# A change to a kernel

A Trainium2 kernel in Tile for eight cores. Each change is traced through the code before it is run; then its result is given, and at the end why.

## The inputs

From the reference program:

~~~python
kernel_name = 'mk_hybrid_d1_jaxref_r8_c45269'
~~~

The reference program's inputs, by name, type and shape, before any split over the cores:

~~~text
L0_attn_a_x: bfloat16 [4, 512, 128]
L0_attn_a_W: bfloat16 [400, 128]
L0_attn_b_Wi: bfloat16 [128, 128]
L0_attn_b_Wf: bfloat16 [128, 128]
L0_attn_b_Wg: bfloat16 [128, 128]
L0_attn_b_conv_i: bfloat16 [128, 4]
L0_attn_b_conv_f: bfloat16 [128, 4]
L0_attn_b_g_norm_weight: bfloat16 [128]
L0_attn_b_Wo: bfloat16 [128, 128]
L0_ffn_gate_w: bfloat16 [8, 128]
L0_ffn_expert_bias: bfloat16 [8]
L0_ffn_w1: bfloat16 [8, 128, 352]
L0_ffn_w2: bfloat16 [8, 352, 128]
L0_ffn_w3: bfloat16 [8, 128, 352]
~~~

## The kernel

This version passes the check below.

~~~python
import numpy as np
import ml_dtypes
from contextlib import ExitStack
import concourse.bass as bass
import concourse.tile as tile
from concourse import mybir
BF, F16, F32 = mybir.dt.bfloat16, mybir.dt.float16, mybir.dt.float32
U32, I32 = mybir.dt.uint32, mybir.dt.int32
A = mybir.AluOpType
AF = mybir.ActivationFunctionType
AX = mybir.AxisListType
PSUM = bass.MemoryType.PSUM
GROUP = [list(range(8))]
EPS = 1e-7
LN_EPS = 1e-5
MAX_F = float(np.exp(72.0))
MAX_RS = 4.0
MIN_NORM, MAX_NORM = 1e-5, 1e37
def input_shard_spec():
    return {"L0_attn_a_x": (("core_a", "core_b"), None, None)}
def _consts():
    i = np.arange(128)
    u, s = i[:, None], i[None, :]
    ident = np.eye(128)
    cen = np.eye(128) - 1.0 / 128
    m1 = ((u > 63) & (u <= s)).astype(float) - ((u <= 63) & (u > s)).astype(float)
    h = np.repeat((i > 63).astype(float)[:, None], 128, 1)
    return np.concatenate([ident, cen, -m1, h, np.ones((128, 128))], 1).astype(ml_dtypes.bfloat16)
def _parity():
    out = []
    for p in range(2):
        u = np.arange(128)[:, None]
        tok = 2 * np.arange(64)[None, :] + p
        pref = (u <= tok).astype(float)
        m1 = ((u > 63) & (u <= tok)).astype(float) - ((u <= 63) & (u > tok)).astype(float)
        h = np.repeat((u > 63).astype(float), 64, 1)
        one, z = np.ones((128, 64)), np.zeros((128, 64))
        out.append(np.concatenate([m1, h, z, m1, pref, one, z, pref], 1))
    return np.stack(out, 1).astype(ml_dtypes.bfloat16)
def _maskbits():
    u = np.arange(128)[:, None]
    out = np.full((128, 2, 198), 0x7FFFFFFF, np.uint32)
    low = np.full((128, 2, 2), MIN_NORM, np.float32)
    low[0, 0, 0] = 3e-8
    out[:, :, 196:198] = low.view(np.uint32)
    for p in range(2):
        tok = 2 * np.arange(64)[None, :] + p
        out[:, p, 0:64] = np.where(u <= tok, 0x7FFFFFFF, 0)
        out[:, p, 128:192] = (u == tok).astype(np.float32).view(np.uint32)
        for j in range(4):
            out[:, p, 192 + j] = ((np.arange(128) // 8) % 4 == j).astype(np.float32).view(np.uint32)
    return out
def _slow():
    u, j = np.arange(128)[:, None], np.arange(768)[None, :]
    tri = (np.arange(128)[None, :] >= u).astype(float)
    hm = (u // 8 == np.arange(16)[None, :]).astype(float)
    tab = np.concatenate([np.zeros((128, 384)), tri, np.ones((128, 384)), hm], 1).astype(ml_dtypes.bfloat16)
    msk = np.stack([np.where(j - 256 <= 2 * u + p, 0.0, -1e30) for p in range(2)]).astype(ml_dtypes.bfloat16)
    return tab, msk
def kernel(tc, ins, outs):
    nc = tc.nc
    g = {k[3:]: v for k, v in ins.items()}
    x_d, out = g["attn_a_x"], outs[0]
    V, S, G, T = nc.vector, nc.scalar, nc.gpsimd, nc.tensor
    cst_d = nc.inline_tensor(_consts(), name="cst_tab")
    par_d = nc.inline_tensor(_parity(), name="par_tab")
    mb_d = nc.inline_tensor(_maskbits(), name="mb_tab")
    slow_tab, slow_msk = _slow()
    st_d = nc.inline_tensor(slow_tab, name="slow_tab")
    sm_d = nc.inline_tensor(slow_msk, name="slow_msk")
    ET = mybir.EngineType
    with ExitStack() as ctx:
        ctx.enter_context(tc.manual_schedule(engines={ET.PE, ET.Activation, ET.DVE, ET.Pool, ET.SP}))
        cp = ctx.enter_context(tc.tile_pool(name="cp", bufs=1))
        us = ctx.enter_context(tc.tile_pool(name="us", bufs=4))
        fh = ctx.enter_context(tc.tile_pool(name="fh", bufs=3))
        ps = ctx.enter_context(tc.tile_pool(name="ps", bufs=1, space=PSUM))
        pre = [""]
        sb = lambda shape, dt, name: cp.tile(shape, dt, name=pre[0] + name)
        psS = lambda name: ps.tile([128, 512], F32, name=name, tag="S", bufs=4)
        psM = lambda name, shape=(128, 512), dt=F32: ps.tile(list(shape), dt, name=name, tag="M", bufs=1)
        psO = lambda name, shape=(128, 512), dt=F32: ps.tile(list(shape), dt, name=name, tag="O", bufs=3)
        cst = sb([128, 640], BF, "cst")
        S.dma_start(out=cst[:, 0:256], in_=cst_d[:, 0:256])
        w_n = sb([100, 4, 128], BF, "w_n")
        nc.sync.dma_start(out=w_n[:], in_=g["attn_a_W"].rearrange("(p k) c -> p k c", k=4))
        xn = sb([128, 4, 128], BF, "xn")
        nc.sync.dma_start(out=xn[:], in_=x_d[0].rearrange("(k p) c -> p k c", p=128))
        junk = sb([128, 512], BF, "junk")
        V.memset(junk[:], 0.0)
        S.preload_act_table_set("natural_log_exp_and_others")
        def warm(n, dst=None):
            if dst is None:
                dst = psS("warm")[:]
            for _ in range(n):
                T.matmul(dst, junk[:, 0:128], junk[:, 0:dst.shape[-1]], start=True, stop=True)
        warm(6)
        pid = nc.partition_id()
        par_i = pid % 2
        mb2 = sb([128, 2, 198], U32, "mb2")
        nc.sync.dma_start(out=mb2[:], in_=mb_d[:])
        nc.sync.dma_start(out=cst[:, 256:640], in_=cst_d[:, 256:640])
        par2 = sb([128, 2, 512], BF, "par2")
        nc.sync.dma_start(out=par2[:], in_=par_d[:])
        gw_n = sb([8, 128], BF, "gw_n")
        nc.sync.dma_start(out=gw_n[:], in_=g["ffn_gate_w"][:, :])
        xo = sb([128, 2, 128], BF, "xo")
        nc.sync.dma_start(out=xo[:], in_=x_d[0].rearrange("(t i q) c -> q i t c", t=2, q=2)[bass.ds(par_i, 1)].rearrange("o i t c -> (o i) t c"))
        ebias = sb([128, 8], BF, "ebias")
        nc.sync.dma_start(out=ebias[:], in_=g["ffn_expert_bias"].rearrange("(o e) -> o e", o=1).broadcast_to([128, 8]))
        w1t = sb([128, 8, 384], BF, "w1t")
        w3t = sb([128, 8, 384], BF, "w3t")
        w2t = sb([128, 8, 3, 128], BF, "w2t")
        nc.sync.dma_start(out=w1t[:, :, 0:352], in_=g["ffn_w1"].rearrange("e d f -> d e f"))
        nc.sync.dma_start(out=w3t[:, :, 0:352], in_=g["ffn_w3"].rearrange("e d f -> d e f"))
        hw = {}
        for nm in ["Wf", "Wi", "Wg", "Wo"]:
            hw[nm] = sb([128, 128], BF, "h" + nm)
            nc.sync.dma_start(out=hw[nm][:], in_=g["attn_b_" + nm][:, :])
        cb = {}
        for nm in ["conv_f", "conv_i"]:
            cb[nm] = sb([128, 128, 4], BF, "cb" + nm)
            nc.sync.dma_start(out=cb[nm][:], in_=g["attn_b_" + nm].rearrange("(o d) k -> o d k", o=1).broadcast_to([128, 128, 4]))
        gnw = sb([128, 1], BF, "gnw")
        nc.sync.dma_start(out=gnw[:], in_=g["attn_b_g_norm_weight"].rearrange("(d o) -> d o", o=1))
        for c in range(3):
            n = 128 if c < 2 else 96
            nc.sync.dma_start(out=w2t[0:n, :, c, :], in_=g["ffn_w2"][:, c * 128:c * 128 + n, :].rearrange("e f d -> f e d"))
        ident, CEN, M1N, HH, ONE = (cst[:, 128 * k:128 * k + 128] for k in range(5))
        one_col = sb([128, 1], F32, "one_col")
        eps_ln = sb([128, 1], F32, "eps_ln")
        mhalf = sb([128, 1], F32, "mhalf")
        one32 = sb([128, 128], F32, "one32")
        KTq = sb([128, 4, 512], F16, "KTq")
        G.memset(KTq[:], 0.0)
        V.memset(one_col[:], 1.0)
        V.memset(eps_ln[:], LN_EPS)
        V.memset(mhalf[:], -0.5)
        V.memset(one32[:], 1.0)
        P1 = sb([128, 16, 128], F16, "P1")
        P5 = sb([128, 16, 128], F16, "P5")
        G.memset(P1[:, :, 0:64], 0.0)
        G.memset(P5[:, :, 0:64], 0.0)
        G.memset(w1t[:, :, 352:384], 0.0)
        G.memset(w3t[:, :, 352:384], 0.0)
        G.memset(w2t[96:128, :, 2, :], 0.0)
        EO = sb([128, 2, 258], F16, "EO")
        G.memset(EO[:, :, 0:2], 0.0)
        def vabs(o, i):
            V.tensor_scalar(out=o.bitcast(U32), in0=i.bitcast(U32), scalar1=0x7FFFFFFF, scalar2=None, op0=A.bitwise_and)
        wps = psM("wps", (128, 4, 128), BF)
        for k in range(4):
            T.transpose(wps[:, k, 0:100], w_n[:, k, :], ident[0:100, 0:100])
        WT = sb([128, 400], BF, "WT")
        S.copy(out=WT[:].rearrange("c (p k) -> c k p", k=4), in_=wps[:, :, 0:100])
        xps = psO("xps", (128, 512), BF)
        for k in range(4):
            T.transpose(xps[:, k * 128:(k + 1) * 128], xn[:, k, :], ident)
        st = sb([128, 4, 6], F32, "st")
        mv = sb([128, 4, 2], F32, "mv")
        rs = sb([128, 4], F32, "rs")
        for k in range(4):
            V.bn_stats(out=st[:, k, :], in_=xn[:, k, :])
        for k in range(4):
            V.bn_aggr(out=mv[:, k, :], in_=st[:, k, :])
        xT = sb([128, 512], BF, "xT")
        V.tensor_copy(out=xT[:], in_=xps[:])
        wc = psS("wc")
        T.matmul(wc[:, 0:400], CEN, WT[:], start=True, stop=True)
        Wh = sb([128, 400], BF, "Wh")
        Wl = sb([128, 400], BF, "Wl")
        S.copy(out=Wh[:], in_=wc[:, 0:400])
        S.activation(out=rs[:], in_=mv[:, :, 1], func=AF.Ln, bias=eps_ln[:])
        S.activation(out=rs[:], in_=rs[:], func=AF.Exp, scale=-0.5)
        tab = sb([128, 198], U32, "tab")
        V.tensor_scalar(out=tab[:], in0=mb2[:, bass.ds(par_i, 1), :].rearrange("p o f -> p (o f)"), scalar1=0x7FFFFFFF,
                        scalar2=None, op0=A.bitwise_and)
        mA = tab[:, 0:128]
        own = tab[:, 128:192].bitcast(F32)
        mq = tab[:, 192:196].bitcast(F32)
        low = tab[:, 196:198].bitcast(F32)
        dgr = sb([128, 4, 64], F32, "dgr")
        V.tensor_tensor(out=dgr[:], in0=own.unsqueeze(1).broadcast_to([128, 4, 64]),
                        in1=rs[:].unsqueeze(2).broadcast_to([128, 4, 64]), op=A.mult)
        V.tensor_tensor(out=Wl[:], in0=wc[:, 0:400], in1=Wh[:], op=A.subtract)
        prs = sb([128, 512], BF, "prs")
        G.tensor_copy(out=prs[:], in_=par2[:, bass.ds(par_i, 1), :].rearrange("p o f -> p (o f)"))
        DA, DB, PA, PB = (prs[:, 128 * k:128 * k + 128] for k in range(4))
        kps, qps, rps = psS("kps"), psS("qps"), psM("rps")
        xqT = xT[:].rearrange("c (i q) -> c q i", q=2)[:, bass.ds(par_i, 1), :].rearrange("c o i -> c (o i)")
        T.matmul(qps[:, 0:256], Wh[:, 0:128], xqT, start=True, stop=False)
        T.matmul(kps[:], Wh[:, 128:256], xT[:], start=True, stop=False)
        gwT = sb([128, 8], F32, "gwT")
        gp = psO("gwp", (128, 8), BF)
        T.transpose(gp[:], gw_n[:], ident[0:8, 0:8])
        gb = sb([128, 8], BF, "gb")
        S.copy(out=gb[:], in_=gp[:])
        gc = psO("gwc", (128, 8))
        T.matmul(gc[:], CEN, gb[:], start=True, stop=True)
        S.copy(out=gwT[:], in_=gc[:])
        T.matmul(rps[:, 0:256], one32[:], dgr[:].rearrange("p a b -> p (a b)"), start=True, stop=True)
        T.matmul(qps[:, 0:256], Wl[:, 0:128], xqT, start=False, stop=True)
        T.matmul(kps[:], Wl[:, 128:256], xT[:], start=False, stop=True)
        rr = sb([128, 256], F32, "rr")
        S.copy(out=rr[:], in_=rps[:, 0:256])
        for q in (0, 1, 2, 3):
            S.copy(out=KTq[32 * q:32 * q + 32, q, :], in_=kps[32 * q:32 * q + 32, :])
        QT = sb([128, 4, 256], F16, "QT")
        Qs = sb([128, 256], F16, "Qs")
        V.tensor_tensor(out=Qs[:], in0=qps[:, 0:256], in1=rr[:], op=A.mult)
        for j in range(4):
            V.tensor_scalar(out=QT[:, j, :], in0=Qs[:], scalar1=mq[:, j:j + 1], scalar2=None, op0=A.mult)
        es = sb([128, 4], F32, "es")
        rs2 = sb([128, 4], F32, "rs2")
        rs3 = sb([128, 4], F32, "rs3")
        G.tensor_tensor(out=rs2[:], in0=rs[:], in1=rs[:], op=A.mult)
        G.tensor_tensor(out=rs3[:], in0=rs2[:], in1=rs[:], op=A.mult)
        V.reciprocal(out=es[:], in_=rs[:])
        G.tensor_scalar(out=es[:], in0=es[:], scalar1=EPS, scalar2=None, op0=A.mult)
        vg = [psO("vg%d" % i, (128, 2, 256)) for i in range(2)]
        for k in range(4):
            o = vg[k // 2][:, k % 2, 0:144]
            T.matmul(o, xT[:, k * 128:(k + 1) * 128], Wh[:, 256:400], start=True, stop=False)
            T.matmul(o, xT[:, k * 128:(k + 1) * 128], Wl[:, 256:400], start=False, stop=True)
        z = sb([128, 4, 16], F32, "z")
        az = sb([128, 4, 16], F32, "az")
        lg = sb([128, 4, 16], F32, "lg")
        lh = sb([128, 4, 16], BF, "lh")
        ll = sb([128, 4, 16], BF, "ll")
        fx = sb([128, 160], F32, "fx")
        f2 = fx[:, 0:64].rearrange("p (k h) -> p k h", k=4)
        e2 = fx[:, 64:160].rearrange("p (c h) -> p c h", c=6)
        Vf = sb([128, 4, 16, 9], F32, "Vf")
        Vh = sb([128, 4, 16, 9], BF, "Vh")
        Vl = sb([128, 4, 16, 9], BF, "Vl")
        f2r = sb([128, 4, 16], F32, "f2r")
        ok = sb([128, 64], F32, "ok")
        okn = sb([128, 2, 2, 16], F32, "okn")
        okr = sb([128, 4], F32, "okr")
        okm = sb([128, 2], BF, "okm")
        def fold(n):
            G.tensor_tensor(out=ok[:, 0:n // 2], in0=ok[:, 0:n // 2], in1=ok[:, n // 2:n], op=A.mult)
        def ok_exponents():
            G.tensor_scalar(out=ok[:], in0=fx[:, 0:64], scalar1=MAX_F, scalar2=None, op0=A.is_le)
            G.tensor_scalar(out=okr[:], in0=rs[:], scalar1=MAX_RS, scalar2=None, op0=A.is_le)
            fold(64)
            fold(32)
        def ok_norms(t, norm):
            G.tensor_scalar(out=okn[:, t, 0], in0=norm, scalar1=MAX_NORM, scalar2=None, op0=A.is_le)
            G.tensor_scalar(out=okn[:, t, 1], in0=norm, scalar1=low[:, t:t + 1], scalar2=None, op0=A.is_ge)
            for b in range(2):
                G.tensor_tensor(out=ok[:, 0:16], in0=ok[:, 0:16], in1=okn[:, t, b], op=A.mult)
        def ok_sum(o):
            fold(16)
            fold(8)
            G.tensor_tensor(out=ok[:, 0:4], in0=ok[:, 0:4], in1=okr[:], op=A.mult)
            G.tensor_tensor(out=okm[:], in0=ok[:, 0:2], in1=ok[:, 2:4], op=A.mult)
            T.matmul(o, ONE, okm[:], start=True, stop=True)
        def values():
            for i in range(2):
                V.tensor_tensor(out=z[:, 2 * i:2 * i + 2], in0=vg[i][:, :, 128:144],
                                in1=rs[:, 2 * i:2 * i + 2].unsqueeze(2).broadcast_to([128, 2, 16]), op=A.mult)
            vabs(az[:], z[:])
            S.activation(out=az[:], in_=az[:], func=AF.Exp, scale=-1.0)
            S.activation(out=az[:], in_=az[:], func=AF.Ln, bias=one_col[:])
            yield
            V.scalar_tensor_tensor(out=lh[:], in0=z[:], scalar=0.0, in1=az[:], op0=A.min, op1=A.subtract)
            V.scalar_tensor_tensor(out=lg[:], in0=z[:], scalar=0.0, in1=az[:], op0=A.min, op1=A.subtract)
            V.tensor_tensor(out=ll[:], in0=lg[:], in1=lh[:], op=A.subtract)
            yield
            fe = psM("fe")
            T.matmul(fe[:, 0:64], M1N, lh[:].rearrange("p a b -> p (a b)"), start=True, stop=False)
            T.matmul(fe[:, 0:64], M1N, ll[:].rearrange("p a b -> p (a b)"), start=False, stop=True)
            combos = [[(DA, 0), (PB, 1)], [(DB, 1)],
                      [(HH, 0), (ONE, 1), (PA, 2), (PB, 3)], [(HH, 1), (PA, 2), (PB, 3)], [(DA, 2), (PB, 3)], [(DB, 3)]]
            for ci, cl in enumerate(combos):
                mm = [(m, l[:, k, :]) for (m, k) in cl for l in (lh, ll)]
                for n_, (m, r) in enumerate(mm):
                    T.matmul(fe[:, 64 + 16 * ci:80 + 16 * ci], m, r, start=(n_ == 0), stop=(n_ == len(mm) - 1))
            S.activation(out=fx[:], in_=fe[:, 0:160], func=AF.Exp)
            yield
            V.tensor_tensor(out=f2r[:], in0=f2, in1=rs3[:].unsqueeze(2).broadcast_to([128, 4, 16]), op=A.mult)
            G.tensor_tensor(out=Vf[:, :, :, 8], in0=f2, in1=rs2[:].unsqueeze(2).broadcast_to([128, 4, 16]), op=A.mult)
            for i in range(2):
                for k in (2 * i, 2 * i + 1):
                    V.tensor_tensor(out=Vf[:, k, :, 0:8], in0=vg[i][:, k % 2, 0:128].rearrange("p (h d) -> p h d", d=8),
                                    in1=f2r[:, k, :].unsqueeze(2).broadcast_to([128, 16, 8]), op=A.mult)
                V.tensor_copy(out=Vh[:, 2 * i:2 * i + 2], in_=Vf[:, 2 * i:2 * i + 2])
                G.tensor_tensor(out=Vl[:, 2 * i:2 * i + 2], in0=Vf[:, 2 * i:2 * i + 2], in1=Vh[:, 2 * i:2 * i + 2], op=A.subtract)
            ok_exponents()
            yield
        Pt = [sb([128, 16, 128], F16, "P0"), P1] + [sb([128, 16, 128], F16, "P%d" % i) for i in (2, 3, 4)] + [P5]
        CB = [(0, 0, 128, True), (1, 64, 128, True), (0, 128, 256, False), (1, 128, 256, False),
              (2, 128, 256, True), (3, 192, 256, True)]
        O = {}
        ORDER = [(0, 0), (0, 1), (2, 0), (1, None), (2, 1), (3, 0), (3, 1), (4, 0), (4, 1), (5, None)]
        sc_t = {}
        def scores_pe(ci, h2):
            kb, c0, c1, masked = CB[ci]
            res = []
            for b in range(2):
                s_ = psS("s")
                qs = (2 * b, 2 * b + 1) if h2 is None else (2 * h2 + b,)
                n = 4 * (c1 - c0)
                for i, q in enumerate(qs):
                    T.matmul(s_[:, i * n:(i + 1) * n], KTq[:, q, kb * 128:(kb + 1) * 128], QT[:, :, c0:c1], start=True, stop=True)
                res.append(s_)
            return res
        us_t = {}
        def scores_abs(g_, b, eng="V"):
            kb, c0, c1, masked = CB[ORDER[g_][0]]
            n = c1 - c0
            nh = 512 // n
            if g_ not in us_t:
                us_t[g_] = us.tile([128, 1024], F32, name="u")
            ub, src = us_t[g_][:, 512 * b:512 * b + 512], sc_t[g_][b]
            if eng == "A":
                S.activation(out=ub, in_=src[:], func=AF.Abs)
            elif masked:
                m = mA[:, 0:n].unsqueeze(1).broadcast_to([128, nh, n])
                V.tensor_tensor(out=ub.rearrange("p (j n) -> p j n", n=n).bitcast(U32),
                                in0=src[:].rearrange("p (j n) -> p j n", n=n).bitcast(U32), in1=m, op=A.bitwise_and)
            else:
                vabs(ub, src[:])
        def scores_sq(g_, half=None):
            ci, h2 = ORDER[g_]
            kb, c0, c1, masked = CB[ci]
            n = c1 - c0
            h0, nh = (0, 16) if h2 is None else (8 * h2, 8)
            u = us_t[g_][:]
            if half is not None:
                nh //= 2
                h0 += half * nh
                u = u[:, 512 * half:512 * half + 512]
            S.activation(out=Pt[ci][:, h0:h0 + nh, 128 - n:128], in_=u.rearrange("p (h n) -> p h n", n=n),
                         func=AF.Square, bias=es[:, kb:kb + 1])
        def pv(g_, half=None):
            ci, h2 = ORDER[g_]
            kb = CB[ci][0]
            hs = list(range(16) if h2 is None else range(8 * h2, 8 * h2 + 8))
            if half is not None:
                hs = hs[half * len(hs) // 2:(half + 1) * len(hs) // 2]
            for h in hs:
                o = O[ci // 2][:, ci % 2, h * 9:h * 9 + 9]
                T.matmul(o, Pt[ci][:, h, :], Vh[:, kb, h, :], start=True, stop=False)
                T.matmul(o, Pt[ci][:, h, :], Vl[:, kb, h, :], start=False, stop=True)
        x1 = [sb([128, 128], F32, "x1_%d" % t) for t in range(2)]
        def combine(t):
            ow = []
            for i in ([0] if t == 0 else [1, 2]):
                o_ = sb([128, 2, 16, 9], F32, "Os%d" % i)
                V.tensor_tensor(out=o_[:].rearrange("p a h d -> p (a h) d"), in0=O[i][:].rearrange("p a (h d) -> p (a h) d", d=9),
                                in1=e2[:, 2 * i:2 * i + 2, :].rearrange("p a h -> p (a h)").unsqueeze(2).broadcast_to([128, 32, 9]), op=A.mult)
                V.tensor_tensor(out=o_[:, 0], in0=o_[:, 0], in1=o_[:, 1], op=A.add)
                ow.append(o_)
                yield
            o_ = ow[0]
            if t == 1:
                V.tensor_tensor(out=o_[:, 0], in0=o_[:, 0], in1=ow[1][:, 0], op=A.add)
            rn = sb([128, 16], F32, "rn%d" % t)
            y = sb([128, 16, 8], F32, "y%d" % t)
            V.reciprocal(out=rn[:], in_=o_[:, 0, :, 8])
            V.tensor_tensor(out=y[:], in0=o_[:, 0, :, 0:8], in1=rn[:].unsqueeze(2).broadcast_to([128, 16, 8]), op=A.mult)
            V.tensor_tensor(out=x1[t][:], in0=y[:].rearrange("p h d -> p (h d)"), in1=xo[:, t, :], op=A.add)
            ok_norms(t, o_[:, 0, :, 8])
            yield
        def slow_attention():
            tb = sb([128, 912], BF, "tb")
            mk = sb([128, 768], BF, "mk")
            nc.sync.dma_start(out=tb[:], in_=st_d[:])
            nc.sync.dma_start(out=mk[:], in_=sm_d[bass.ds(par_i, 1)].rearrange("o p f -> (o p) f"))
            tri = sb([128, 912], F32, "tri")
            V.tensor_copy(out=tri[:], in_=tb[:])
            xh = sb([128, 4, 128], F32, "xh")
            pt = psS("xhT")
            for k in range(4):
                V.tensor_scalar(out=xh[:, k, :], in0=xn[:, k, :], scalar1=mv[:, k, 0:1], scalar2=rs[:, k:k + 1], op0=A.subtract, op1=A.mult)
                T.transpose(pt[:, 128 * k:128 * k + 128], xh[:, k, :], id32[:])
            xhT = sb([128, 512], F32, "xhT")
            V.tensor_copy(out=xhT[:], in_=pt[:])
            W32 = sb([128, 400], F32, "W32")
            V.tensor_copy(out=W32[:], in_=WT[:])
            Q32, K32, V32 = sb([128, 256], F32, "Q32"), sb([128, 512], F32, "K32"), sb([128, 4, 128], F32, "V32")
            pq, pk, pv_ = psS("pq"), psS("pk"), psS("pv")
            T.matmul(pq[:, 0:256], W32[:, 0:128], xhT[:].rearrange("c (i q) -> c q i", q=2)[:, bass.ds(par_i, 1), :].rearrange("c o i -> c (o i)"),
                     start=True, stop=True)
            V.tensor_copy(out=Q32[:], in_=pq[:, 0:256])
            T.matmul(pk[:], W32[:, 128:256], xhT[:], start=True, stop=True)
            V.tensor_copy(out=K32[:], in_=pk[:])
            for k in range(4):
                T.matmul(pv_[:, 128 * k:128 * k + 128], xhT[:, 128 * k:128 * k + 128], W32[:, 256:384], start=True, stop=True)
            V.tensor_copy(out=V32[:].rearrange("p k c -> p (k c)"), in_=pv_[:])
            eps = sb([128, 1], F32, "eps")
            V.memset(eps[:], EPS)
            col = lambda nm: fh.tile([128, 1], F32, name="slow" + nm, bufs=2)
            for h in range(16):
                gl = us.tile([128, 4, 128], F32, name="gl", bufs=2)
                V.tensor_scalar(out=gl[:], in0=lg[:, :, h].unsqueeze(2).broadcast_to([128, 4, 128]), scalar1=-1.0, scalar2=None, op0=A.mult)
                pg = psO("pg")
                for k in range(4):
                    T.matmul(pg[:], gl[:, k, :], tri[:, 384 - 128 * k:896 - 128 * k], start=(k == 0), stop=(k == 3))
                for t in range(2):
                    nk = 256 * (t + 1)
                    qm = fh.tile([128, 128], F32, name="qm", bufs=2)
                    V.tensor_scalar(out=qm[:], in0=Q32[:, 128 * t:128 * t + 128], scalar1=tri[:, 896 + h:897 + h], scalar2=None, op0=A.mult)
                    ps_ = psS("slowS")
                    T.matmul(ps_[:, 0:nk], qm[:], K32[:, 0:nk], start=True, stop=True)
                    zt = us.tile([128, 512], F32, name="zt", bufs=2)
                    zz = zt[:, 0:nk]
                    vabs(zz, ps_[:, 0:nk])
                    S.activation(out=zz, in_=zz, func=AF.Ln, bias=eps[:])
                    V.scalar_tensor_tensor(out=zz, in0=zz, scalar=2.0, in1=pg[:, 0:nk], op0=A.mult, op1=A.add)
                    V.tensor_tensor(out=zz, in0=zz, in1=mk[:, 256 - 256 * t:512], op=A.add)
                    mx, sm = col("mx"), col("sm")
                    V.tensor_reduce(out=mx[:], in_=zz, axis=AX.X, op=A.max)
                    V.tensor_scalar(out=mx[:], in0=mx[:], scalar1=-1.0, scalar2=None, op0=A.mult)
                    S.activation(out=zz, in_=zz, func=AF.Exp, bias=mx[:])
                    V.tensor_reduce(out=sm[:], in_=zz, axis=AX.X, op=A.add)
                    V.reciprocal(out=sm[:], in_=sm[:])
                    pT = psS("slowT")
                    for k in range(nk // 128):
                        T.transpose(pT[:, 128 * k:128 * k + 128], zt[:, 128 * k:128 * k + 128], id32[:])
                    zT = us.tile([128, 512], F32, name="zT", bufs=2)
                    V.tensor_copy(out=zT[:, 0:nk], in_=pT[:, 0:nk])
                    po = psM("slowO", (128, 8))
                    for k in range(nk // 128):
                        T.matmul(po[:], zT[:, 128 * k:128 * k + 128], V32[:, k, 8 * h:8 * h + 8], start=(k == 0), stop=(k == nk // 128 - 1))
                    V.scalar_tensor_tensor(out=x1[t][:, 8 * h:8 * h + 8], in0=po[:], scalar=sm[:], in1=xo[:, t, 8 * h:8 * h + 8], op0=A.mult, op1=A.add)
        ebf = sb([128, 8], F32, "ebf")
        id32 = sb([128, 128], F32, "id32")
        id16 = sb([128, 128], F16, "id16")
        G.tensor_copy(out=ebf[:], in_=ebias[:])
        G.tensor_copy(out=id32[:], in_=ident)
        G.tensor_copy(out=id16[:], in_=ident)
        def rstd(x, nm):
            s6 = sb([128, 6], F32, nm + "s6")
            m2 = sb([128, 2], F32, nm + "m2")
            ve = sb([128, 1], F32, nm + "ve")
            r = sb([128, 1], F32, nm + "r")
            V.bn_stats(out=s6[:], in_=x)
            V.bn_aggr(out=m2[:], in_=s6[:])
            V.tensor_scalar(out=ve[:], in0=m2[:, 1:2], scalar1=LN_EPS, scalar2=None, op0=A.add)
            G.tensor_tensor(out=r[:], in0=ve[:], in1=mhalf[:], op=A.pow)
            return m2, r
        def prologue(x, nm, res):
            M = psM(nm + "M")
            T.transpose(M[:, 0:128], x[:], id32[:])
            xTr = sb([128, 128], F32, nm + "xT")
            S.copy(out=xTr[:], in_=M[:, 0:128])
            m2, r = rstd(x[:], nm)
            T.matmul(M[:, 128:136], xTr[:], gwT[:], start=True, stop=True)
            res.append(M)
            yield
            x16 = sb([128, 128], F16, nm + "x16")
            mx = sb([128, 1], F32, nm + "mx")
            V.tensor_reduce(out=mx[:], in_=M[:, 128:136], axis=AX.X, op=A.max)
            yield
            d = sb([128, 8], F32, nm + "d")
            ex = sb([128, 8], F32, nm + "ex")
            sm = sb([128, 1], F32, nm + "sm")
            V.tensor_scalar(out=d[:], in0=M[:, 128:136], scalar1=mx[:], scalar2=r[:], op0=A.subtract, op1=A.mult)
            if nm == "m0":
                S.activation(out=ex[:], in_=d[:], func=AF.Exp, accum_out=sm[:])
            else:
                th = sb([128, 8], F32, nm + "th")
                S.activation(out=th[:], in_=d[:], func=AF.Tanh, scale=0.5)
            V.tensor_scalar(out=x16[:], in0=x[:], scalar1=m2[:, 0:1], scalar2=r[:], op0=A.subtract, op1=A.mult)
            yield
            if nm != "m0":
                V.tensor_scalar(out=d[:], in0=th[:], scalar1=-1.0, scalar2=1.0, op0=A.mult, op1=A.add)
                V.reciprocal(out=d[:], in_=d[:])
                V.scalar_tensor_tensor(out=ex[:], in0=th[:], scalar=1.0, in1=d[:], op0=A.add, op1=A.mult, accum_out=sm[:])
            sbi = sb([128, 8], F32, nm + "sbi")
            m8 = sb([128, 8], F32, nm + "m8")
            ws = sb([128, 8], F32, nm + "ws")
            rsm = sb([128, 1], F32, nm + "rsm")
            V.scalar_tensor_tensor(out=sbi[:], in0=ebf[:], scalar=sm[:], in1=ex[:], op0=A.mult, op1=A.add)
            V.reciprocal(out=rsm[:], in_=sm[:])
            V.max(out=m8[:], in_=sbi[:])
            V.tensor_scalar(out=ex[:], in0=ex[:], scalar1=rsm[:], scalar2=None, op0=A.mult)
            V.scalar_tensor_tensor(out=ws[:], in0=sbi[:], scalar=m8[:, 1:2], in1=ex[:], op0=A.is_ge, op1=A.mult)
            if nm == "m0":
                S.preload_act_table_set("silu_and_others")
            yield
            dg = fh.tile([128, 8, 128], F16, name="dg", bufs=2)
            for e in (0, 3, 1, 2, 7, 4, 5, 6):
                if nm == "m0" and e in (3, 7):
                    G.tensor_scalar(out=dg[:, e, :], in0=id16[:], scalar1=ws[:, e:e + 1], scalar2=None, op0=A.mult)
                elif nm != "m0" and e in (3, 6, 7):
                    S.activation(out=dg[:, e, :], in_=id16[:], func=AF.Copy, scale=ws[:, e:e + 1])
                else:
                    V.tensor_scalar(out=dg[:, e, :], in0=id16[:], scalar1=ws[:, e:e + 1], scalar2=None, op0=A.mult)
            xs = fh.tile([128, 8, 128], F16, name="xs", bufs=2)
            xp = [psS(nm + "xp") for b in range(2)]
            for b in range(2):
                T.matmul(xp[b][:], x16[:], dg[:, 4 * b:4 * b + 4, :].rearrange("p e n -> p (e n)"), start=True, stop=True)
            yield
            S.copy(out=xs[:, 0:4, :], in_=xp[0][:].rearrange("p (e n) -> p e n", e=4))
            (S.copy if nm == "m1" else V.tensor_copy)(out=xs[:, 4:8, :], in_=xp[1][:].rearrange("p (e n) -> p e n", e=4))
            res[0] = xs
            yield
        def ffn(res, x, xout, nm):
            xs = res[0]
            acc = psO(nm + "acc", (128, 128))
            hhs = {}
            def w2(un):
                for n_ in range(4):
                    e, c = (4 * un + n_) // 3, (4 * un + n_) % 3
                    T.matmul(acc[:], hhs[un][:, n_ * 128:(n_ + 1) * 128], w2t[:, e, c, :],
                             start=(un == 0 and n_ == 0), stop=(un == 5 and n_ == 3))
            abuf = {}
            def up(un):
                ch = [((4 * un + n_) // 3, (4 * un + n_) % 3) for n_ in range(4)]
                abuf[un] = a = [psS(nm + "a%d" % b) for b in range(2)]
                for b, w_ in enumerate((w1t, w3t)):
                    for n_, (e, c) in enumerate(ch):
                        T.matmul(a[b][:, n_ * 128:(n_ + 1) * 128], w_[:, e, c * 128:(c + 1) * 128], xs[:, e, :], start=True, stop=True)
            up(0)
            yield
            for un in range(6):
                if un < 5:
                    up(un + 1)
                if un:
                    w2(un - 1)
                a = abuf[un]
                sl = fh.tile([128, 512], F32, name="sl")
                hhs[un] = fh.tile([128, 512], F16, name="hh")
                S.activation(out=sl[:], in_=a[0][:], func=AF.Silu)
                V.tensor_tensor(out=hhs[un][:], in0=sl[:], in1=a[1][:], op=A.mult)
                yield
            w2(5)
            V.tensor_tensor(out=xout, in0=acc[:], in1=x[:], op=A.add)
            yield
        cw = {}
        wo = sb([128, 128], F16, "wo")
        def hgrn_weights():
            for nm, cn in (("Wf", "conv_f"), ("Wi", "conv_i")):
                cw[nm] = sb([128, 4, 128], F16, "cw" + nm)
                for k in range(4):
                    G.tensor_tensor(out=cw[nm][:, k, :], in0=hw[nm][:], in1=cb[cn][:, :, k], op=A.mult)
            gn32 = sb([128, 1], F32, "gn32")
            G.tensor_scalar(out=gn32[:], in0=gnw[:], scalar1=-0.5, scalar2=None, op0=A.mult)
            G.tensor_scalar(out=wo[:], in0=hw["Wo"][:], scalar1=gn32[:], scalar2=None, op0=A.mult)
        x2 = [sb([128, 128], F32, "x2_%d" % t) for t in range(2)]
        x3 = [sb([128, 128], F32, "x3_%d" % t) for t in range(2)]
        x4 = [sb([128, 128], BF, "x4_%d" % t) for t in range(2)]
        sg = [sb([128, 128], F32, "sg_%d" % t) for t in range(2)]
        hS = sb([128, 512], F32, "hS")
        every = [sb([128, 8, 128 + 2 * t], F16, "every%d" % t) for t in range(2)]
        mines = [sb([128, 128 + 2 * t], F16, "mine%d" % t) for t in range(2)]
        flag = sb([128, 1], I32, "flag")
        fin = [sb([128, 8, 128], BF, "fin%d" % t) for t in range(2)]
        def send(t, cc):
            nm = "l2%d" % t
            m2, r = rstd(x2[t][:], nm)
            yield
            xh = sb([128, 128], F16, nm + "xh")
            V.tensor_scalar(out=xh[:], in0=x2[t][:], scalar1=m2[:, 0:1], scalar2=r[:], op0=A.subtract, op1=A.mult)
            tp = psM(nm + "tp", (128, 512), F16)
            T.transpose(tp[:, 0:128], xh[:], id16[:])
            yield
            mine = mines[t]
            V.tensor_copy(out=mine[:, 0:128], in_=tp[:, 0:128])
            cc.remote_dma_broadcast_einops(every[t][:], mine[:], remote_sem=cc.sems[t], repeat="R p f -> S p R f")
            yield
            gp = psM(nm + "gp")
            T.matmul(gp[:, 0:128], hw["Wg"][:], mine[:, 0:128], start=True, stop=True)
            S.activation(out=sg[t][:], in_=gp[:, 0:128], func=AF.Silu)
            yield
        def hgrn(t, cc):
            nm = "hg%d" % t
            cc.wait_inc(cc.sems[t], 16, acquire=[every[t][:]])
            ev = every[t][:, :, 0:128].rearrange("p (b q) f -> p b q f", q=2)
            V.tensor_copy(out=EO[:, :, 2 + 128 * t:130 + 128 * t], in_=ev[:, bass.ds(pid // 2, 1), :, :].rearrange("p o q f -> p (o q) f"))
            b0 = 2 + 128 * t
            E_ = lambda sh: EO[:, 0, b0 - sh:b0 + 128 - sh]
            O_ = lambda sh: EO[:, 1, b0 - sh:b0 + 128 - sh]
            taps = [[(3, E_(0)), (2, O_(1)), (1, E_(1)), (0, O_(2))], [(3, O_(0)), (2, E_(0)), (1, O_(1)), (0, E_(1))]]
            Th = sb([128, 256], F32, nm + "Th")
            Fg = sb([128, 256], F32, nm + "Fg")
            si = sb([128, 256], F32, nm + "si")
            il = lambda t_: t_[:].rearrange("p (i q) -> p q i", q=2)
            pr = []
            for wn in ("Wf", "Wi"):
                pr.append(psS(nm + wn))
                for q in range(2):
                    for n_, (k, rhs) in enumerate(taps[q]):
                        T.matmul(pr[-1][:, 128 * q:128 * q + 128], cw[wn][:, k, :], rhs, start=(n_ == 0), stop=(n_ == 3))
                yield
            S.activation(out=il(Th), in_=pr[0][:, 0:256].rearrange("p (q i) -> p q i", q=2), func=AF.Tanh, scale=0.5)
            S.activation(out=il(si), in_=pr[1][:, 0:256].rearrange("p (q i) -> p q i", q=2), func=AF.Silu)
            yield
            V.tensor_scalar(out=Fg[:], in0=Th[:], scalar1=0.5, scalar2=0.5, op0=A.mult, op1=A.add)
            V.scalar_tensor_tensor(out=si[:], in0=Th[:], scalar=1.0, in1=si[:], op0=A.subtract, op1=A.mult)
            V.tensor_tensor_scan(out=hS[:, 256 * t:256 * t + 256], data0=Fg[:], data1=si[:],
                                 initial=(0.0 if t == 0 else hS[:, 255:256]), op0=A.mult, op1=A.add)
            yield
            ho = hS[:, 256 * t:256 * t + 256].rearrange("p (i q) -> p q i", q=2)[:, bass.ds(par_i, 1), :].rearrange("p o i -> p (o i)")
            sq = sb([128, 128], F32, nm + "sq")
            o2 = sb([128, 128], F16, nm + "o2")
            S.activation(out=sq[:], in_=ho, func=AF.Square)
            V.tensor_tensor(out=o2[:], in0=ho, in1=sg[t][:], op=A.mult)
            op_ = psS(nm + "op")
            T.matmul(op_[:, 128:129], sq[:], one_col[:], start=True, stop=True)
            T.matmul(op_[:, 0:128], o2[:], wo[:], start=True, stop=True)
            yield
            ve = sb([128, 1], F32, nm + "ve")
            r = sb([128, 1], F32, nm + "r")
            V.tensor_scalar(out=ve[:], in0=op_[:, 128:129], scalar1=0.25 / 128, scalar2=LN_EPS, op0=A.mult, op1=A.add)
            G.tensor_tensor(out=r[:], in0=ve[:], in1=mhalf[:], op=A.pow)
            yield
            V.scalar_tensor_tensor(out=x3[t][:], in0=op_[:, 0:128], scalar=r[:], in1=x2[t][:], op0=A.mult, op1=A.add)
            yield
        def gather_send(t, cc):
            cc.remote_dma_broadcast_einops(fin[t][:], x4[t][:], remote_sem=cc.sems[2 + t], repeat="R p f -> S p R f")
        def gather_out(t, cc):
            cc.wait_inc(cc.sems[2 + t], 16, acquire=[fin[t][:]])
            nc.sync.dma_start(out=out.rearrange("b (t i q) c -> t i b (q c)", t=2, q=2)[t],
                              in_=fin[t][:].rearrange("p (b q) c -> p b (q c)", q=2))
        def mix(*gens, pat):
            for c in pat:
                next(gens[int(c)], None)
            for ge in gens:
                for _ in ge:
                    pass
        G_ = {}
        def run(text):
            for w in text.split():
                if w[0] == "W":
                    for i in range(3):
                        if i not in O:
                            O[i] = psO("O%d" % i, (128, 2, 144))
                    warm(int(w[1:]), O[2][:].rearrange("p a b -> p (a b)"))
                elif w[0] == "R":
                    O[3] = psO("warmO")
                elif w[0] == "w":
                    if 3 not in O:
                        O[3] = psO("warmO")
                    warm(int(w[1:]), O[3][:])
                elif w[0] in "SEQP":
                    half = None
                    if w[-1] in "ab":
                        half, w = "ab".index(w[-1]), w[:-1]
                    gi = int(w[1:].rstrip("x"))
                    if w[0] == "S":
                        sc_t[gi] = scores_pe(*ORDER[gi])
                    elif w[0] == "E":
                        for b in ([0, 1] if half is None else [half]):
                            scores_abs(gi, b, "A" if w[-1] == "x" else "V")
                    elif w[0] == "Q":
                        scores_sq(gi, half)
                    else:
                        for i in range(3):
                            if i not in O:
                                O[i] = psO("O%d" % i, (128, 2, 144))
                        pv(gi, half)
                else:
                    for _ in range(int(w[1:] or 1)):
                        next(G_[w[0]], None)
        r0, r1, r2, r3 = [], [], [], []
        G_.update(v=values(), c=combine(0), p=prologue(x1[0], "m0", r0), d=combine(1), q=prologue(x1[1], "m1", r1))
        run("S0 S1 v E0 S2 Q0 v2 E1 S3 W6 E2x S4 Q1 v")
        hgrn_weights()
        run("E3 S5 Q3 E4 P0 P1 P3 S6 Q2 E5 S7 W2 Q4 E6x S8 W2 P2 c2 P4 Q5 E7a p S9 P5 W2 E7b Q6 p P6 E8a p E8b Q7 P7 w2 E9a E9b Q8 P8 w3 Q9a Q9b p w2")
        run("P9a P9b p d2 p")
        with tc.collective(replica_groups=GROUP, shared_outs=[every[0][:], every[1][:], fin[0][:], fin[1][:]], sems=4) as cc:
            G_.update(f=ffn(r0, x1[0], x2[0][:], "f0"), g=ffn(r1, x1[1], x2[1][:], "f1"), s=send(0, cc), t=send(1, cc), h=hgrn(0, cc), i=hgrn(1, cc))
            run("f d f q f q2 f q2 f2")
            oks = psM("oks")
            ok_sum(oks[:, 0:2])
            V.tensor_scalar(out=mines[1][:, 128:130], in0=oks[:, 0:2], scalar1=127.5, scalar2=None, op0=A.is_le)
            run("q g f2")
            run("g s g2 s g s2 g3")
            run("t h t h w2 h t h w2 t h w2 i i w2 h h")
            G_.update(p=prologue(x3[0], "n0", r2), q=prologue(x3[1], "n1", r3))
            run("w2 i h p i p w2 p i i p w2 i q p p")
            G_.update(f=ffn(r2, x3[0], x4[0][:], "g0"), g=ffn(r3, x3[1], x4[1][:], "g1"))
            run("R f2 q f q2 f q f q f q g f2")
            gather_send(0, cc)
            run("g9")
            gather_send(1, cc)
            V.tensor_reduce(out=flag[:], in_=every[1][:, :, 128:130], axis=AX.XY, op=A.max)
            gather_out(0, cc)
            gather_out(1, cc)
        unsafe = nc.values_load(flag[0:1, 0:1], engines=(ET.PE, ET.Activation, ET.DVE, ET.Pool, ET.SP), min_val=0, max_val=1)
        with tc.If(unsafe > 0):
            pre[0] = "slow_"
            slow_attention()
            with tc.collective(replica_groups=GROUP, shared_outs=[every[0][:], every[1][:], fin[0][:], fin[1][:]], sems=4) as cc:
                for t in range(2):
                    res = []
                    mix(prologue(x1[t], "m%d" % t, res), pat="")
                    mix(ffn(res, x1[t], x2[t][:], "f%d" % t), send(t, cc), pat="0" * 9)
                for t in range(2):
                    res = []
                    mix(hgrn(t, cc), pat="")
                    mix(prologue(x3[t], "n%d" % t, res), pat="")
                    mix(ffn(res, x3[t], x4[t][:], "g%d" % t), pat="")
                    gather_send(t, cc)
                    gather_out(t, cc)
~~~

## The check

Each version is built for the chip and then run in the instruction-level simulator with its race detector on. The run must end, and the outputs must be finite and agree with the reference within bounds. A version can fail by a data race, a semaphore race, a deadlock, NaN or inf, wrong values, a read of memory that it has not written, or a refusal by the build. The simulator fills memory that was never written with NaN and refuses most reads of bytes that still belong to an earlier tile. Tile gives a tile its slot at its first write; tiles of one tag take their slots in the order in which the code first writes them, while other ready work may be reordered; a deadlock over slots is found when the kernel is built. The race detector takes semaphore waits and drains, with what follows from them, as order. Queue order serves between TensorE's matmuls and transposes, except in the row-tile case below; on another engine it does not order a compute instruction's write after an earlier compute instruction's read, whatever the distance. It also counts as data races, when nothing orders them, two engines on one PSUM bank and 32-partition quadrant, reads included; two matmuls from different row tiles of one tiling mode into one bank and quadrant; and two Pool instructions in which different Q7 cores both read or both write the same 16 partitions, the cores being counted from each operand's start partition. A wait on an engine's compute instruction covers its earlier compute instructions. Most reads of SBUF or PSUM bytes last written under another tensor's name are refused, padding included.

## Change 1, to the kernel above

~~~diff
--- before.py
+++ after.py
@@ -491,7 +491,7 @@
                 else:
                     V.tensor_scalar(out=dg[:, e, :], in0=id16[:], scalar1=ws[:, e:e + 1], scalar2=None, op0=A.mult)
             xs = fh.tile([128, 8, 128], F16, name="xs", bufs=2)
-            xp = [psS(nm + "xp") for b in range(2)]
+            xp = [psS(nm + "xp"), psS(nm + "xp")] if nm == "m0" else [psM(nm + "xp"), psO(nm + "xp")]
             for b in range(2):
                 T.matmul(xp[b][:], x16[:], dg[:, 4 * b:4 * b + 4, :].rearrange("p e n -> p (e n)"), start=True, stop=True)
             yield
@@ -526,6 +526,7 @@
                 sl = fh.tile([128, 512], F32, name="sl")
                 hhs[un] = fh.tile([128, 512], F16, name="hh")
                 S.activation(out=sl[:], in_=a[0][:], func=AF.Silu)
+                yield
                 V.tensor_tensor(out=hhs[un][:], in0=sl[:], in1=a[1][:], op=A.mult)
                 yield
             w2(5)
@@ -572,6 +573,7 @@
             cc.wait_inc(cc.sems[t], 16, acquire=[every[t][:]])
             ev = every[t][:, :, 0:128].rearrange("p (b q) f -> p b q f", q=2)
             V.tensor_copy(out=EO[:, :, 2 + 128 * t:130 + 128 * t], in_=ev[:, bass.ds(pid // 2, 1), :, :].rearrange("p o q f -> p (o q) f"))
+            yield
             b0 = 2 + 128 * t
             E_ = lambda sh: EO[:, 0, b0 - sh:b0 + 128 - sh]
             O_ = lambda sh: EO[:, 1, b0 - sh:b0 + 128 - sh]
@@ -592,6 +594,7 @@
             yield
             V.tensor_scalar(out=Fg[:], in0=Th[:], scalar1=0.5, scalar2=0.5, op0=A.mult, op1=A.add)
             V.scalar_tensor_tensor(out=si[:], in0=Th[:], scalar=1.0, in1=si[:], op0=A.subtract, op1=A.mult)
+            yield
             V.tensor_tensor_scan(out=hS[:, 256 * t:256 * t + 256], data0=Fg[:], data1=si[:],
                                  initial=(0.0 if t == 0 else hS[:, 255:256]), op0=A.mult, op1=A.add)
             yield
@@ -661,23 +664,21 @@
         G_.update(v=values(), c=combine(0), p=prologue(x1[0], "m0", r0), d=combine(1), q=prologue(x1[1], "m1", r1))
         run("S0 S1 v E0 S2 Q0 v2 E1 S3 W6 E2x S4 Q1 v")
         hgrn_weights()
-        run("E3 S5 Q3 E4 P0 P1 P3 S6 Q2 E5 S7 W2 Q4 E6x S8 W2 P2 c2 P4 Q5 E7a p S9 P5 W2 E7b Q6 p P6 E8a p E8b Q7 P7 w2 E9a E9b Q8 P8 w3 Q9a Q9b p w2")
-        run("P9a P9b p d2 p")
+        run("E3 S5 Q3 E4 P0 P1 P3 S6 Q2 E5 S7 W2 Q4 E6x S8 W2 P2 c2 P4 Q5 E7a p S9 P5 W2 E7b Q6 p P6 E8a p E8b Q7 P7 w2 E9a E9b Q8 P8 w1 Q9a Q9b p")
+        run("P9a w1 P9b p d2 p")
         with tc.collective(replica_groups=GROUP, shared_outs=[every[0][:], every[1][:], fin[0][:], fin[1][:]], sems=4) as cc:
             G_.update(f=ffn(r0, x1[0], x2[0][:], "f0"), g=ffn(r1, x1[1], x2[1][:], "f1"), s=send(0, cc), t=send(1, cc), h=hgrn(0, cc), i=hgrn(1, cc))
-            run("f d f q f q2 f q2 f2")
+            run("f f d f f q f f q q q q f f q f f g f f f")
             oks = psM("oks")
             ok_sum(oks[:, 0:2])
             V.tensor_scalar(out=mines[1][:, 128:130], in0=oks[:, 0:2], scalar1=127.5, scalar2=None, op0=A.is_le)
-            run("q g f2")
-            run("g s g2 s g s2 g3")
-            run("t h t h w2 h t h w2 t h w2 i i w2 h h")
+            run("g g s g g s g g s g g s g g g g h g")
             G_.update(p=prologue(x3[0], "n0", r2), q=prologue(x3[1], "n1", r3))
-            run("w2 i h p i p w2 p i i p w2 i q p p")
+            run("t h h h h t t h h t w2 h h p i i i p i p i i p w1 i q i i q p p")
             G_.update(f=ffn(r2, x3[0], x4[0][:], "g0"), g=ffn(r3, x3[1], x4[1][:], "g1"))
-            run("R f2 q f q2 f q f q f q g f2")
+            run("f f q f f q q f f q f f q f f g f f f")
             gather_send(0, cc)
-            run("g9")
+            run("g15")
             gather_send(1, cc)
             V.tensor_reduce(out=flag[:], in_=every[1][:, :, 128:130], axis=AX.XY, op=A.max)
             gather_out(0, cc)
~~~

### Trace

1. The diff, hunk by hunk.
 - `prologue`: `xp` stays on tag S for "m0". For m1, n0 and n1 it becomes one tag M tile (1 slot) and one tag O tile (3 slots).
 - `ffn`: a `yield` is added between `S.activation(... AF.Silu)` and the multiply into `hhs[un]`.
 - `hgrn`: one `yield` after the copy into `EO`, and one before the scan into `hS`.
 - Run strings: warm-ups move, `R` goes, `g9` becomes `g15`, and all `f`, `g`, `h`, `i`, `p`, `q`, `s`, `t` sequences inside the collective are rewritten.

2. Operand legality of the new `xp`. `psM` and `psO` default to (128, 512) F32, which is 2 KiB per partition, one bank. The matmul writes 512 fp32 columns, within the one-bank limit the Trainium skill gives on its PSUM page. The readers are `S.copy` and `V.tensor_copy`, both able to read PSUM. This closes.

3. Counts before the collective. `prologue` has six yields. The p tokens are after E7a, Q6, E8a and Q9b, then after P9b and after d2: six, so `res[0] = xs` is set before the first `f`. `w1` between P9a and P9b writes `O[3]`, a different tile from `O[2]`. `d2` reads `O[1]` and `O[2]`; the third `d` writes `x1[1]` before the first `q`. This closes.

4. Resumptions that `ffn` now needs. The first next runs `up(0)` to its `yield`. Each trip of `for un in range(6)` has two yields, so trips take nexts 2 to 13: un 0 takes 2 (up(1), Silu) and 3 (multiply); un 2 takes 6 and 7; un 5 takes 12 (w2(4), Silu) and 13 (multiply). `w2(5)` and `V.tensor_tensor(out=xout, in0=acc[:], in1=x[:], op=A.add)` run on next 14. Before the change the figure was 1 + 6 + 1 = 8, and the old strings gave "f d f q f q2 f q2 f2" = 6 plus "q g f2" = 2, exactly 8.

5. Does the new string supply 14? "f f d f f q f f q q q q f f q f f g f f f" splits as f f, f f, f f, f f, f f, f f f: 2+2+2+2+2+3 = 13. The other tokens are one `d`, six `q` and one `g`, 21 in all. The next string, "g g s g g s g g s g g s g g g g h g", holds no `f`; the third holds none either. `G_.update(f=ffn(r2, ...))` then replaces the generator, and dropping a suspended generator runs no further line. So for f0 the add into `x2[0]` is never traced on the fast path.

6. Who else writes `x2[0]`? It is `sb([128, 128], F32, "x2_0")` in a one-slot pool, passed as `xout` only to f0 and, after the `tc.If`, to the slow path's `ffn`. No memset touches it. The first `s` in the second string runs `rstd(x2[t][:], nm)` with t = 0, whose `V.bn_stats(out=s6[:], in_=x)` reads all 128 columns. No write under that name precedes it. Later `V.tensor_scalar(out=xh[:], in0=x2[t][:], ...)` and the `x3[0]` add in `hgrn` read it too. The suspicion holds on every schedule.

7. The matching counts elsewhere. `g` receives 1 + 13 = 14, so `x2[1]` is written. `s` receives four, its full count. `h` gets 1+4+2+2 = 9 and `i` gets 3+1+2+1+2 = 9, the nine yields `hgrn` now has. The second ffn pair: "f f q f f q q f f q f f q f f g f f f" again gives 13 `f`, so `x4[0]` is also unwritten when `gather_send(0, cc)` sends it. `g15` with the earlier `g` covers the other half.

8. Tag S while f and g overlap. At next 10 of f, up(5) holds two slots, and up(4) holds the other two. Token `g` then writes `up(0)` of g, needing up(4)'s slots; up(4)'s second tile is read by the multiply of next 11, traced later. That multiply is on VectorE and needs only earlier TensorE and ScalarE work, so TensorE merely waits. This closes.

9. Tag M in the third string: "... p w1 i q i i q p p". Token q1 writes `n1M`, q2 reads it for `mx`, and q3, which reads `M[:, 128:136]` for `d`, falls in the next string. Between them p5 writes `xp[0]` on tag M, whose one slot `n1M` still holds until q3. Then p6 has `V.tensor_copy` read `xp[1]`, whose matmul follows that of `xp[0]` on TensorE. With VectorE kept in written order under `manual_schedule`, `d` of q3 stands behind that copy: TensorE waits for `d`, `d` for the copy, and the copy for TensorE. This is a slot cycle, unless `d` may move ahead.

10. Weighing. Two faults stand. The missing fourteenth `f` leaves `x2[0]` with no writer before `send(0)` reads it; it is independent of scheduling and comes earlier in program order. The tag M cycle comes later and depends on VectorE keeping its written order; were the unwritten tile let through to slot assignment, the build would stop there instead. The forecast is a read of never-written memory, with a deadlock as the nearest alternative.

Verdict before the run: it reads memory that it has not written, or goes out of bounds (chance of passing: 3 in 100).

### Result

The version deadlocked.

~~~text
concourse.bass_interp.DeadlockException: Deadlock detected!
Tile n0xp_1203 (needed by I-1205, InstMatmult from kernel.py::496) is waiting for a slot of tag 'M' of pool 'ps' (bufs=1); all of that tag's slots are held by n1M_1172.
If the tiles on a line above must be live at the same time, raise bufs= for their tag or give some of them another tag.
Core 0, ins I-1206, InstMatmult from kernel.py::496 deadlocked waiting for instruction I-1205, InstMatmult from kernel.py::496 to start in instruction I-1206
Core 0, ins I-1207, InstTensorCopy from kernel.py::498 deadlocked waiting for instruction I-1205, InstMatmult from kernel.py::496 to complete in instruction I-1207
Core 0, ins I-1208, InstTensorCopy from kernel.py::499 deadlocked waiting for instruction I-1206, InstMatmult from kernel.py::496 to complete in instruction I-1208
Core 0, ins I-1212, InstMatmult from kernel.py::517 deadlocked waiting for instruction I-1207, InstTensorCopy from kernel.py::498 to complete in instruction I-1212
Core 0, ins I-1212, InstMatmult from kernel.py::517 deadlocked waiting for instruction I-1206, InstMatmult from kernel.py::496 to start in instruction I-1212
Core 0, ins I-1213, InstMatmult from kernel.py::517 deadlocked waiting for instruction I-1207, InstTensorCopy from kernel.py::498 to complete in instruction I-1213
Core 0, ins I-1213, InstMatmult from kernel.py::517 deadlocked waiting for instruction I-1212, InstMatmult from kernel.py::517 to start in instruction I-1213
Core 0, ins I-1214, InstMatmult from kernel.py::517 deadlocked waiting for instruction I-1213, InstMatmult from kernel.py::517 to start in instruction I-1214
Core 0, ins I-1214, InstMatmult from kernel.py::517 deadlocked waiting for instruction I-1212, Ins
~~~

## Trying a fix

Step 9 found it: n0xp_1203 (I-1205) wants tag M's slot, held by n1M_1172, whose q3 read is VectorE-ordered behind I-1208. Running p5 and p6 before q1 cures this. Steps 5 and 7's missing fourteenth f, and q1 reading x3[1] before i9 writes it, also need mending.

~~~diff
--- before.py
+++ after.py
@@ -669,5 +669,5 @@
         with tc.collective(replica_groups=GROUP, shared_outs=[every[0][:], every[1][:], fin[0][:], fin[1][:]], sems=4) as cc:
             G_.update(f=ffn(r0, x1[0], x2[0][:], "f0"), g=ffn(r1, x1[1], x2[1][:], "f1"), s=send(0, cc), t=send(1, cc), h=hgrn(0, cc), i=hgrn(1, cc))
-            run("f f d f f q f f q q q q f f q f f g f f f")
+            run("f f d f f q f f q q q q f f q f f g f f f f")
             oks = psM("oks")
             ok_sum(oks[:, 0:2])
@@ -675,7 +675,7 @@
             run("g g s g g s g g s g g s g g g g h g")
             G_.update(p=prologue(x3[0], "n0", r2), q=prologue(x3[1], "n1", r3))
-            run("t h h h h t t h h t w2 h h p i i i p i p i i p w1 i q i i q p p")
+            run("t h h h h t t h h t w2 h h p i i i p i p i i p w1 i i i p p q q")
             G_.update(f=ffn(r2, x3[0], x4[0][:], "g0"), g=ffn(r3, x3[1], x4[1][:], "g1"))
-            run("f f q f f q q f f q f f q f f g f f f")
+            run("f f q f f q q f f q f f q f f g f f f f")
             gather_send(0, cc)
             run("g15")
~~~

The last read of n0M is in p3, so p5 gets tag M's slot; the copies in p6 free it for n1M. All nine i tokens now precede q1, and each f generator receives fourteen, so x2[0], x3[1] and x4[0] are written before use. Tag O never needs more than three live tiles, and each tag S wait ends with a multiply that needs only earlier work. The remaining risk is an ordering across cores or a slot wait missed in this count. Chance of passing: 88 in 100.

The patched version passed the check.

The run confirms that the three edited strings pass together; no hunk was tested alone, nor was it run on a chip. It cures the fault. It gives up placing n1's first two prologue steps before n0's last two; the change's tags stay. Placing q1 before `i8` and `i9` was itself a fault, so moving it after them gives up nothing. Keeping n0's `xp` on tag S was another place to break the cycle. The forecast's "each tag S wait ends with a multiply" is false: the `Silu` read frees `a[0]`.

## Why change 1 failed

The rule is the message's own: a tag with bufs=1 holds one live tile, so its holder's last reader must not stand behind work that waits for the next tile. Before the change the order `q p p` was safe because `xp` was on tag S.

No run reached two more faults; the code shows both. A generator runs only as far as it is resumed: the add into `xout` stands in the fourteenth resumption of `ffn`, and each string gave f 13. A read also has to be traced after its write: q1 transposes `x3[1]`, which `hgrn` writes in its ninth resumption, while only seven `i` tokens preceded q1. Before the change all seven resumptions that `hgrn` then had came before q1.

On a chip. The build stops while the instructions are being ordered, so no program exists and nothing reaches a chip.

The trace in hindsight. Step 9 found the cycle exactly, but step 10 ranked it second: "The missing fourteenth `f` leaves `x2[0]` with no writer". It put the unwritten read first because it "comes earlier in program order". The check's own text settles this: a deadlock over slots is found when the kernel is built, while never-written memory is filled with NaN by the simulator. Being certain on every schedule did not make the unwritten read earlier. Step 9 had left the VectorE order open with "unless `d` may move ahead"; the run shows that `d` did not.

The counts of step 5 hold, and step 7's totals hold too, nine `i` included. Step 7 compared totals only, and so missed that the last two `i` came after q1, which reads `x3[1]`. "Two faults stand" was one short. The failing run stopped before it could show either unwritten read; the patched version mends both: f gets 14 in each string, and q1 follows the ninth `i`.

To carry over. When a tile moves to a tag whose slots may all be held, trace across interleaved generators whether the holder's last reader stands, in its engine's issue order or through its inputs, behind work that waits for the new tile. A last reader written after the new tile's first write is safe when neither the work it needs nor the work ahead of it in its engine's issue order waits for that tile, as in step 8. Rank a slot cycle found at build time ahead of any fault that only the simulator can meet. When yields are added, check where each resumption falls as well as how many there are.
